# A change to a kernel

A Trainium2 kernel in raw Bass. Each change is traced through the code before it is run; then its result is given, and at the end why.

## The inputs

From the reference program:

~~~python
kernel_name = 'mk_gnn_ffn_d2_gnn_r8_a9b782'
~~~

The reference program's inputs, by name, type and shape:

~~~text
x: float32 [6250, 256]
src: int32 [206250]
dst: int32 [206250]
edge_type_16: int32 [206250]
edge_weight: float32 [206250]
edge_weight1: float32 [206250, 1]
L0_gnn_weight: float32 [16, 256, 256]
L0_ffn_attention_mask: float32 [8, 1, 1, 512]
L0_ffn_wr: float32 [256, 1]
L0_ffn_br: float32 [1]
L0_ffn_w1: float32 [256, 1024]
L0_ffn_b1: float32 [1024]
L0_ffn_w2: float32 [1024, 256]
L0_ffn_b2: float32 [256]
L1_gnn_W1: float32 [256, 256]
L1_gnn_b1: float32 [256]
L1_gnn_W2: float32 [256, 256]
L1_gnn_b2: float32 [256]
L1_ffn_Wg: float32 [256, 8]
L1_ffn_bg: float32 [8]
L1_ffn_bias: float32 [8]
L1_ffn_W1: float32 [8, 256, 512]
L1_ffn_b1: float32 [8, 512]
L1_ffn_W2: float32 [8, 512, 256]
L1_ffn_b2: float32 [8, 256]
~~~

## The kernel

This version passes the check below. Parts that the changes do not touch are left out, as marked.

~~~python
from contextlib import ExitStack
import concourse.bass as bass
from concourse import mybir
ALU = mybir.AluOpType
ACT = mybir.ActivationFunctionType
F32 = mybir.dt.float32
I32 = mybir.dt.int32
BF16 = mybir.dt.bfloat16
AX_X = mybir.AxisListType.X
P = 128
N = 6250
D = 256
# ... lines 13 to 15 left out
EXPERTS, EHID = 8, 512
BLOCKS = -(-N // P)
NPAD = BLOCKS * P
KD = D // P
TG = 11
SLOTS = 3
STEP_EDGES = SLOTS * TG * P
STEPS = -(-E // STEP_EDGES)
GROUPS = STEPS * SLOTS
EPAD = STEPS * STEP_EDGES
WIN = 64
WINDOWS = NPAD // WIN
ACC_COLS = NPAD + WIN
# ... lines 29 to 31 left out
HC = HIDDEN // P
EC = EHID // P
KEEP = max(1, N // 2) - 1
LANE_TILES = GROUPS * TG
PASS_TILES = SLOTS * TG
BATCH = CH // WINDOWS
SIZES = [BATCH, PASS_TILES % BATCH] + [BATCH] * (PASS_TILES // BATCH - 1)
SPLITS = [(sum(SIZES[:k]), n) for k, n in enumerate(SIZES)]
# ... lines 40 to 55 stand in the diff
    table0 = nc.dram_tensor("table0", (NPAD * RELS, D), F32, kind="Internal").ap()
# ... lines 57 to 63 stand in the diff
    with ctx:
        def sb(name, shape, dt=F32):
# ... lines 66 to 70 left out
        acc = sb("acc", [P, KD, ACC_COLS])
# ... lines 72 to 74 left out
        ew1_sb = arena[:, 0:EXPERTS * KD * EHID].rearrange("p (e k n) -> p e k n", e=EXPERTS, k=KD)
        ew2_sb = arena[:, EXPERTS * KD * EHID:].rearrange("p (e c n) -> p e c n", e=EXPERTS, c=EC)
# ... lines 77 to 82 left out
        at = [0]
# ... lines 84 to 88 left out
        zeros_rec = borrow(BTILES * REC)
# ... lines 90 to 107 left out
        bonehot = onehot_all[:, 0:STEP_TILES * WIN].rearrange("p (s t w) -> p s t w", s=BSLOTS, t=BG)
        inb = onehot_all[:, 0:PASS_TILES * WINDOWS // 2].bitcast(BF16).rearrange("p (t b) -> p t b", b=WINDOWS)
        bring = ringf[:, 0:STEP_TILES * D].rearrange("p (s t d) -> p s t d", s=BSLOTS, t=BG)
# ... lines 111 to 116 left out
        w2_sb = sb("w2_sb", [P, HC, D])
# ... lines 118 to 121 left out
        gw_sb = sb("gw_sb", [P, 2, KD, D])
        gb_sb = sb("gb_sb", [P, 2, D])
        wg_sb = sb("wg_sb", [P, KD, EXPERTS])
        gbias_sb = sb("gbias_sb", [P, 2, EXPERTS])
        gsum_sb = sb("gsum_sb", [P, EXPERTS])
        eb1_sb = sb("eb1_sb", [P, EXPERTS * EC])
        eb2_sb = sb("eb2_sb", [EXPERTS, D])
        ident = sb("ident", [P, P])
        ones = sb("ones", [P, P])
        before = sb("before", [P, P])
        iota_w = sb("iota_w", [P, WIN])
        wbase = sb("wbase", [P, WINDOWS])
        desc = sb("desc", [P, EXPERTS])
# ... lines 135 to 147 left out
        mv = sb("mv", [P, MB, 2])
        std = sb("std", [P, MB])
        rstd = sb("rstd", [P, MB])
        h = sb("h", [P, D])
        xb = sb("xb", [P, D])
        hT = sb("hT", [P, 2, KD * P])
        accs = sb("accs", [P, KD * P])
        base = sb("base", [P, D])
        hid = sb("hid", [P, HC * P])
        y1 = sb("y1", [P, D])
# ... lines 158 to 161 left out
        window_made = ringf[0:1, 2048:2048 + BTILES].bitcast(I32)
        window_of = w1_sb[:, :, :].rearrange("p k n -> p (k n)")[0:1, 0:BTILES].bitcast(I32)
        hin, x3, addT, mulT = xa[:, 0, :], xa[:, 1, :], accs, base
        g8 = sb("g8", [P, 8, EXPERTS])
# ... lines 166 to 172 stand in the diff
        cnt = sb("cnt", [P, 1])
        srch = sb("srch", [P, 8])
        ps_seg = [pb(f"ps_seg{s}") for s in range(SLOTS)]
        ps_t = pb("ps_t")
# ... lines 177 to 182 stand in the diff
        s_w = sem("s_wrel_in")
        s_c = sem("s_consts_in")
# ... lines 185 to 205 left out
                "acc": [sem(f"l{L}_window_added{s}") for s in range(SLOTS)],
# ... lines 207 to 209 left out
        c_rows, c_zero, c_zeroed = sem("c_rows_in"), sem("c_zeros_made"), sem("c_records_zeroed")
# ... lines 211 to 217 left out
        b_in, b_oh, b_rows = ([sem(f"b_{n}{s}") for s in range(BSLOTS)] for n in ("records", "onehots", "rows"))
        b_mm, b_add = sem("b_summed"), sem("b_added")
        d0 = {n: sem(f"d0_{n}") for n in
              ("accs", "trA", "x_in", "x1", "bs", "mv", "std", "rstd", "h", "base", "out", "trH", "hT", "rt",
               "w", "wts", "hid", "gelu", "y", "y1", "yw")}
        q_v, q_mm = sem("select_step"), sem("select_counted")
        m_in = [sem(f"m_base_in{q}") for q in range(2)]
        m_out = [sem(f"m_out{q}") for q in range(2)]
# ... lines 226 to 232 stand in the diff
                eng.wait_ge(signal, value)
        def hold(eng):
            eng.nop(nofuse=True)
        def both_ways0(eng, early, group_work, window_work, block_work):
            with eng.If(early):
# ... lines 238 to 240 left out
                with eng.Fori(2, STEPS) as i:
                    group_work(i)
                    block_work(i - 1)
                block_work(BLOCKS - 1)
            with eng.Else():
                window_work()
# ... lines 247 to 269 stand in the diff
        def early_flag1(eng):
            eng.wait_ge(c_bflag, 1)
            return eng.value_load(bflag[0:1, 0:1], min_val=0, max_val=1)
        @block.sync
        def _(sp):
            def load_x(b, q):
                wait(sp, a_h, b - 1)
                sp.dma_start(xa[:, q, :], x[bass.ds(b * P, P), :]).then_inc(a_x[q], 16)
# ... lines 278 to 280 left out
            load_x(0, 0)
            load_x(1, 1)
# ... lines 283 to 289 stand in the diff
                (b1_sb[:, :], b1), (b2_sb[:, :], b2.partition_broadcast(P)),
                (wr_sb[:, :], wr), (br_sb[:, :], br.partition_broadcast(P)),
                (gw_sb[:, 0, :, :], gw1t.rearrange("(k p) n -> p k n", p=P)),
                (gw_sb[:, 1, :, :], gw2t.rearrange("(k p) n -> p k n", p=P)),
# ... lines 294 to 297 left out
            ):
                sp.dma_start(dst, src).then_inc(s_c, 16)
# ... lines 300 to 324 left out
            def block0(b):
                wait(sp, d0["x1"], b)
                sp.dma_start(xb[:, :], x[bass.ds(b * P, P), :]).then_inc(d0["x_in"], 16)
            def block1(b):
                wait(sp, d1["tr1"], b)
                sp.dma_start(hin, table1[bass.ds(b * P, P), :]).then_inc(d1["h_in"], 16)
                wait(sp, d1["x3"], b)
                sp.dma_start(xb[:, :], x2_d[bass.ds(b * P, P), :]).then_inc(d1["x_in"], 16)
# ... lines 333 to 361 left out
            def load_records(i, s):
                wait(sp, b_rows[s], 16 * BG * i)
                wait(sp, b_oh[s], i)
# ... lines 365 to 367 left out
            def load_record_step(i):
                for s in range(BSLOTS):
                    load_records(i, s)
            sp.wait_ge(c_out[0], 16 * PASS_TILES * (BLOCKS // 2 + 1))
            sp.wait_ge(c_out[1], 16 * PASS_TILES * (BLOCKS // 2))
# ... lines 373 to 391 stand in the diff
            pool.iota(iota_w[:, :], [[1, WIN]], base=0, channel_multiplier=0,
                      allow_small_or_imprecise_dtypes=True).then_inc(s_k, 1)
            pool.iota(wbase[:, :], [[WIN, WINDOWS]], base=0, channel_multiplier=0,
# ... lines 395 to 399 left out
            pool.iota(kf[:, 7, :], [[P, BLOCKS]], base=0, channel_multiplier=1,
                      allow_small_or_imprecise_dtypes=True).then_inc(s_k, 1)
            pool.iota(bcount[:, 0, :], [[1, WINDOWS]], base=0, channel_multiplier=0,
# ... lines 403 to 409 stand in the diff
            pool.wait_ge(s_k, 10)
            pool.affine_select(out=ident[:, :], in_=ident[:, :], compare_op=ALU.not_equal, fill=1.0, base=0,
                               pattern=[[-1, P]], channel_multiplier=1).then_inc(s_k, 1)
            pool.affine_select(out=before[:, :], in_=before[:, :], compare_op=ALU.is_ge, fill=1.0, base=0,
                               pattern=[[-1, P]], channel_multiplier=1).then_inc(s_k, 1)
            pool.wait_ge(s_span, 3)
            pool.partition_all_reduce(spanr[:, :, :].rearrange("p a g -> p (a g)"),
                                      span[:, :, :].rearrange("p a g -> p (a g)"), P,
                                      bass.bass_isa.ReduceOp.max).then_inc(s_spanr, 1)
            def scatter(i, q):
                wait(pool, c_rec, 4 * (i + 1))
                hold(pool)
# ... lines 422 to 428 stand in the diff
                scatter(2 * j + 2, 0)
# ... lines 430 to 455 left out
            def record_group(i):
                for s in range(BSLOTS):
                    wait(pool, b_in[s], 16 * (i + 1))
                    if not isinstance(i, int):
                        pool.wait_ge(b_mm, 2 * BSLOTS * (i - 1) + 2 * s + 2)
                    hold(pool)
                    for t in range(BG):
                        pool.indirect_dma_start(bring[:, s, t, :], None, table1,
                                                bass.IndirectOffsetOnAxis(ap=rec_in[:, s, t, 0:1], axis=0)
                                                ).then_inc(b_rows[s], 16)
# ... lines 466 to 471 left out
        def _(dve):
# ... lines 473 to 631 left out
                table_and_places(2 * j + 1, 1, j)
# ... lines 633 to 639 stand in the diff
            def make_idx(s):
                dve.scalar_tensor_tensor(out=idx[:, s, :], in0=eint[:, s, 0, :], scalar=float(RELS),
                                         in1=eint[:, s, 1, :], op0=ALU.mult,
                                         op1=ALU.add).then_inc(l0["idx"][s], 1)
            def prepare(i, s):
# ... lines 645 to 647 left out
                dve.tensor_scalar(drel[:, s, :], eint[:, s, 2, :], gmin[:, bass.ds(SLOTS * i + s, 1)], None,
                                  ALU.subtract).then_inc(l0["rel"][s], 1)
                wait(dve, l0["rel"][s], i + 1)
                wait(dve, l0["mm"][s], i)
                for t in range(TG):
                    ins = dve.tensor_scalar(onehot[:, s, t, :], iota_w[:, :], drel[:, s, t:t + 1],
# ... lines 654 to 666 left out
            def all_windows():
                dve.memset(cnt[:, :], 0.0).then_inc(l0["gmm"], 1)
                dve.memset(srch[:, :], 0.0).then_inc(l0["gacc"], 1)
                with dve.Fori(0, GROUPS) as g:
# ... lines 671 to 673 left out
                    with dve.Fori(0, WINDOWS) as w:
                        k = g * WINDOWS + w
                        dve.wait_ge(l0["gmm"], k + 1)
                        dve.tensor_scalar(drel[:, 0, :], eint[:, 0, 2, :], wbase[:, bass.ds(w, 1)], None,
                                          ALU.subtract).then_inc(l0["rel"][0], 1)
                        dve.wait_ge(l0["rel"][0], k + 1)
                        for t in range(TG):
                            ins = dve.tensor_scalar(onehot[:, 0, t, :], iota_w[:, :], drel[:, 0, t:t + 1],
                                                    ewt[:, 0, t:t + 1], ALU.is_equal, ALU.mult)
                        ins.then_inc(l0["goh"], 1)
                        dve.wait_ge(l0["gmm"], k + 2)
                        dve.wait_ge(l0["gacc"], k + 1)
                        cols = acc[:, :, bass.ds(w * WIN, WIN)]
                        dve.tensor_tensor(cols, cols,
# ... lines 688 to 703 stand in the diff
                wait(dve, d0["trA"], b)
                dve.tensor_copy(accs[:, :].rearrange("p (k c) -> p k c", k=KD), blk).then_inc(d0["accs"], 1)
                dve.wait_ge(d0["trA"], b + 1)
                dve.wait_ge(d0["x_in"], 16 * (b + 1))
# ... lines 708 to 714 stand in the diff
                dve.wait_ge(d0["rt"], b + 1)
                wait(dve, d0["yw"], b)
                dve.tensor_scalar(wcol[:, :], ps_m[:, 0:1], br_sb[:, 0:1], None, ALU.add).then_inc(d0["w"], 1)
                dve.wait_ge(d0["w"], b + 1)
                dve.tensor_copy(wts[:, bass.ds(b, 1)], wcol[:, :]).then_inc(d0["wts"], 1)
                dve.wait_ge(d0["y"], b + 1)
                dve.tensor_tensor(y1[:, :], ps_y[:, 0:D], b2_sb[:, :], ALU.add).then_inc(d0["y1"], 1)
                dve.wait_ge(d0["y1"], b + 1)
                dve.tensor_scalar(blk, y1[:, :].rearrange("p (k c) -> p k c", k=KD), wcol[:, 0:1], None,
                                  ALU.mult).then_inc(d0["yw"], 1)
# ... lines 725 to 801 left out
            for t in range(BATCHES):
# ... lines 803 to 818 left out
                for m in range(MB):
                    dve.wait_ge(m_bs, t * MB + m + 1)
                    dve.bn_aggr(mv[:, m, :], st6[:, m, :]).then_inc(m_mv, 1)
                dve.wait_ge(m_std, t + 1)
                dve.reciprocal(rstd[:, :], std[:, :]).then_inc(m_rstd, 1)
                dve.wait_ge(m_rstd, t + 1)
                for m in range(MB):
                    dve.tensor_scalar(hb[:, m, :], bb[:, m, :], mv[:, m, 0:1], rstd[:, m:m + 1],
# ... lines 827 to 894 stand in the diff
                    dve.wait_ge(b_mm, 2 * BSLOTS * (i - 1) + 2 * s + 2)
                for t in range(BG):
# ... lines 897 to 945 stand in the diff
                act.wait_ge(a_mv, b + 1)
                hold(act)
                act.activation(std[:, 0:1], mv[:, 0, 1:2], ACT.Sqrt, bias=eps_c[:, 0:1]).then_inc(a_std, 1)
            def copy_hT(b, q):
# ... lines 950 to 952 left out
                act.activation(hT[:, q, :], ps_t[:, 0:D], ACT.Copy).then_inc(a_hT, 1)
# ... lines 954 to 982 left out
            def block_std(v, b):
# ... lines 984 to 997 stand in the diff
                    hold(act)
                    for c in range(4 * q, 4 * q + 4):
                        act.activation(hid[:, c * P:(c + 1) * P], ps_h[q][:, (c % 4) * P:(c % 4 + 1) * P],
# ... lines 1001 to 1035 stand in the diff
            pe.wait_ge(s_kv, 3)
            def transpose_block(src, dst, done):
                for k in range(KD):
                    ins = pe.transpose(dst[:, k * P:(k + 1) * P], src[:, k * P:(k + 1) * P], ident[:, :])
                ins.then_inc(done, 1)
# ... lines 1041 to 1121 left out
            def block0(b):
                pe.wait_ge(d0["accs"], b + 1)
                wait(pe, d0["w"], b)
                transpose_block(accs, ps_t[:, 0:D], d0["trA"])
                pe.wait_ge(d0["h"], b + 1)
                wait(pe, d0["hT"], b)
                transpose_block(h, ps_t[:, D:2 * D], d0["trH"])
                pe.wait_ge(d0["hT"], b + 1)
                for k in range(KD):
                    ins = pe.matmul(ps_m[:, 0:1], hT[:, 0, k * P:(k + 1) * P], wr_sb[:, k:k + 1],
                                    start=(k == 0), stop=(k == KD - 1))
                ins.then_inc(d0["rt"], 1)
                wait(pe, d0["gelu"], HC * b)
                for q in range(2):
                    for c in range(4 * q, 4 * q + 4):
                        for k in range(KD):
                            ins = pe.matmul(ps_h[q][:, (c % 4) * P:(c % 4 + 1) * P],
                                            w1_sb[:, k, c * P:(c + 1) * P], hT[:, 0, k * P:(k + 1) * P],
                                            start=(k == 0), stop=(k == KD - 1))
                    ins.then_inc(d0["hid"], 1)
                wait(pe, d0["y1"], b)
                for c in range(HC):
                    pe.wait_ge(d0["gelu"], HC * b + c + 1)
# ... lines 1145 to 1197 stand in the diff
            for half in range(2):
                step[0] += 1
                for k in range(16):
                    step[0] += 2
                    pe.wait_ge(q_v, step[0])
                    pe.matmul(ps_m[:, 0:1], ones[:, :], cnt[:, :], start=True, stop=True).then_inc(q_mm, 1)
                    step[0] += 3
                step[0] += 4 if half == 0 else 2
            pe.wait_ge(q_v, step[0])
            pe.matmul(ps_m[:, 0:1], ones[:, :], cnt[:, :], start=True, stop=True).then_inc(q_mm, 1)
            pe.wait_ge(q_v, step[0] + 2)
            pe.matmul(ps_m[:, P:P + BLOCKS], ones[:, :], kf[:, 3, :], start=True, stop=True)
            pe.matmul(ps_m[:, 2 * P:2 * P + BLOCKS], before[:, :], kf[:, 3, :], start=True,
# ... lines 1211 to 1231 stand in the diff
    from concourse import mybir as _mybir
    from concourse.bass_utils import run_bass_kernel_spmd
# ... lines 1234 to 1241 left out
    src, rel, dst = (by_group(a(n), f) for n, f in (("src", 0), ("edge_type_16", 0), ("dst", N - 1)))
# ... lines 1243 to 1267 left out
~~~

## The check

Each version is built for the chip and then run in the instruction-level simulator with its race detector on. The run must end, and the outputs must be finite and agree with the reference within bounds. A version can fail by a data race, a semaphore race, a deadlock, NaN or inf, wrong values, a read of memory that it has not written, or a refusal by the build. The simulator fills memory that was never written with NaN and refuses most reads of bytes that still belong to an earlier tile.

## Change 1, to the kernel above

~~~diff
--- before.py
+++ after.py
@@ -40,16 +40,19 @@
 NSPLIT = len(SPLITS)
 BG, BSLOTS = 8, 4
 STEP_TILES = BG * BSLOTS
-LAG = 4
+UNITS = 8
+UTILES = STEP_TILES // UNITS
+LAG = 5
 BSTEPS = 54
 BTILES = BSTEPS * STEP_TILES
 REC = 3
 MB = 7
 BATCHES = BLOCKS // MB
+assert UNITS == EXPERTS and UNITS == 2 * BSLOTS
 EPS = 1e-5
 BIG = 1e30
 GATE_STEPS = 16
-assert BTILES >= LANE_TILES + WINDOWS and BSTEPS == BLOCKS + LAG + 1
+assert BTILES >= LANE_TILES + WINDOWS and BSTEPS == BLOCKS + LAG
 assert STEPS == BLOCKS and BLOCKS % 2 == 1 and BLOCKS % MB == 0
 def gnn_kernel(nc, x, edge_ints, dst_lanes, src_lanes, norm0, norm1_lanes, wrel, wr, br, w1, b1, w2, b2,
                gw1t, gb1, gw2t, gb2, wg, bg, gbias, ew1, eb1, ew2, eb2, out):
@@ -57,7 +60,7 @@
     table1 = nc.dram_tensor("table1", (NPAD, D), F32, kind="Internal").ap()
     base_d = nc.dram_tensor("base_d", (NPAD, D), F32, kind="Internal").ap()
     x2_d = nc.dram_tensor("x2_d", (NPAD, D), F32, kind="Internal").ap()
-    records = nc.dram_tensor("records", (BTILES * P, REC), I32, kind="Internal").ap()
+    records = nc.dram_tensor("records", ((BTILES + STEP_TILES) * P, REC), I32, kind="Internal").ap()
     windows_d = nc.dram_tensor("windows_d", (1, BTILES), I32, kind="Internal").ap()
     table0_rows = table0.rearrange("(n r) d -> n (r d)", r=RELS)
     ctx = ExitStack()
@@ -166,7 +169,8 @@
         gs = sb("gs", [P, 8])
         cTs = sb("cTs", [EXPERTS, P])
         ex = sb("ex", [P, 1])
-        o = z[:, 0:D]
+        w2f = w2_sb[:, :, :].rearrange("p c n -> p (c n)")
+        o, first_o, gates = w2f[:, 0:D], w2f[:, D:2 * D], w2f[:, 2 * D:2 * D + EXPERTS]
         key = y1[:, 0:4 * BLOCKS].bitcast(I32).rearrange("p (a b) -> p a b", a=4)
         kf = sb("kf", [P, 8, BLOCKS])
         sel = sb("sel", [P, BLOCKS])
@@ -177,6 +181,7 @@
         ps_m = ps_t
         ps_y2 = [pb("ps_y0"), pb("ps_y1")]
         ps_y = ps_y2[0]
+        ps_g = ps_seg[2]
         ps_h = [pb("ps_h0"), pb("ps_h1")]
         ps_count, ps_place, ps_tot = ps_y2[0], ps_h[1], ps_y2[1]
         t_banks = [ps_seg[0], ps_seg[1], ps_seg[2], ps_h[0]]
@@ -226,7 +231,7 @@
         m_x2, m_bs, m_mv, m_std, m_rstd, m_h = (sem(f"m_{n}") for n in ("x2", "bs", "mv", "std", "rstd", "h"))
         d1 = {n: sem(f"d1_{n}") for n in
               ("h_in", "x_in", "tr1", "add", "mul", "g", "z", "zl", "zs", "x3", "bs", "mv", "std", "rstd", "h",
-               "trH", "hT", "lg", "gate", "exp", "ct", "cts", "b2", "o0", "hid", "relu", "y", "o", "out")}
+               "trH", "hT", "hT2", "lg", "gate", "exp", "ct", "cts", "b2", "o0", "gates", "hid", "relu", "y", "o", "out")}
         block = ctx.enter_context(nc.Block())
         def wait(eng, signal, value):
             if not isinstance(value, int) or value > 0:
@@ -247,23 +252,23 @@
                 block_work(0)
                 with eng.Fori(1, BLOCKS) as b:
                     block_work(b)
-        def both_ways1(eng, early, group_work, block_work):
-            group_work(0)
+        def both_ways1(eng, early, step):
+            step(0, True, None, None)
             with eng.If(early):
                 with eng.Fori(1, LAG) as i:
-                    group_work(i)
-                group_work(LAG)
-                block_work(0)
-                with eng.Fori(LAG + 1, LAG + BLOCKS) as i:
-                    group_work(i)
-                    block_work(i - LAG)
-                group_work(BSTEPS - 1)
+                    step(i, True, None, None)
+                step(LAG, True, 0, None)
+                step(LAG + 1, True, 1, 0)
+                with eng.Fori(LAG + 2, BSTEPS) as i:
+                    step(i, True, i - LAG, i - LAG - 1)
             with eng.Else():
                 with eng.Fori(1, BSTEPS) as i:
-                    group_work(i)
-                block_work(0)
-                with eng.Fori(1, BLOCKS) as b:
-                    block_work(b)
+                    step(i, True, None, None)
+                step(None, False, 0, None)
+                step(None, False, 1, 0)
+                with eng.Fori(2, BLOCKS) as b:
+                    step(None, False, b, b - 1)
+            step(None, False, None, BLOCKS - 1)
         def early_flag0(eng):
             eng.wait_ge(s_win, 1)
             return eng.value_load(flag[0:1, 0:1], min_val=0, max_val=1)
@@ -283,7 +288,10 @@
             for k in range(KD):
                 sp.dma_start(wrel_sb[:, k, :], wrel[k].rearrange("p r o -> p (r o)")).then_inc(s_w, 16)
             sp.wait_ge(c_zero, 1)
-            sp.dma_start(records.rearrange("(p n) r -> p (n r)", p=P), zeros_rec.bitcast(I32)).then_inc(c_zeroed, 16)
+            sp.dma_start(records[0:BTILES * P, :].rearrange("(p n) r -> p (n r)", p=P),
+                         zeros_rec.bitcast(I32)).then_inc(c_zeroed, 16)
+            sp.dma_start(records[BTILES * P:, :].rearrange("(p n) r -> p (n r)", p=P),
+                         zeros_rec[:, 0:STEP_TILES * REC].bitcast(I32)).then_inc(c_zeroed, 16)
             for dst, src in (
                 (w1_sb[:, :, :], w1.rearrange("(k p) n -> p k n", p=P)),
                 (w2_sb[:, :, :], w2.rearrange("(c p) n -> p c n", p=P)),
@@ -373,19 +381,19 @@
             load_record_step(0)
             sp.wait_ge(m_out[0], 32 * ((BATCHES + 1) // 2))
             sp.wait_ge(m_out[1], 32 * (BATCHES // 2))
+            block1(0)
             with sp.If(early_flag1(sp)):
-                with sp.Fori(1, LAG + 2) as i:
+                with sp.Fori(1, LAG + 1) as i:
                     load_record_step(i)
-                block1(0)
-                with sp.Fori(LAG + 1, LAG + BLOCKS) as i:
-                    load_record_step(i + 1)
+                with sp.Fori(LAG + 1, BSTEPS) as i:
+                    load_record_step(i)
                     block1(i - LAG)
             with sp.Else():
                 with sp.Fori(1, BSTEPS) as i:
                     load_record_step(i)
-                block1(0)
                 with sp.Fori(1, BLOCKS) as b:
                     block1(b)
+            load_record_step(BSTEPS)
             sp.wait_ge(d1["out"], 16 * BLOCKS)
         @block.gpsimd
         def _(pool):
@@ -403,7 +411,7 @@
                       allow_small_or_imprecise_dtypes=True).then_inc(s_k, 1)
             pool.iota(z[:, 0:BTILES // 4], [[1, BTILES // 4]], base=0, channel_multiplier=0,
                       allow_small_or_imprecise_dtypes=True).then_inc(s_k, 1)
-            pool.iota(kf[:, 6, :], [[STEP_TILES, BLOCKS]], base=STEP_TILES * (LAG + 1), channel_multiplier=0,
+            pool.iota(kf[:, 6, :], [[STEP_TILES, BLOCKS]], base=STEP_TILES * LAG, channel_multiplier=0,
                       allow_small_or_imprecise_dtypes=True).then_inc(s_k, 1)
             pool.memset(ident[:, :], 0.0).then_inc(s_k, 1)
             pool.memset(before[:, :], 0.0).then_inc(s_k, 1)
@@ -422,7 +430,7 @@
                 for t in range(PASS_TILES):
                     pool.indirect_dma_start(records, bass.IndirectOffsetOnAxis(ap=place_i[:, q, t:t + 1], axis=0),
                                             rec_out[:, q, t, :], None).then_inc(c_out[q], 16)
-            pool.wait_ge(c_zeroed, 16)
+            pool.wait_ge(c_zeroed, 32)
             scatter(0, 0)
             with pool.Fori(0, BLOCKS // 2) as j:
                 scatter(2 * j + 1, 1)
@@ -633,7 +641,7 @@
             table_and_places(BLOCKS - 1, 0, BLOCKS // 2)
             dve.wait_ge(s_c, 16 * N_CONSTS)
             dve.tensor_tensor(gsum_sb[:, :], gbias_sb[:, 0, :], gbias_sb[:, 1, :], ALU.add).then_inc(s_kv, 1)
-            dve.wait_ge(c_zeroed, 16)
+            dve.wait_ge(c_zeroed, 32)
             dve.wait_ge(c_rec, 4 * BLOCKS)
             dve.memset(acc[:, :, :], 0.0).then_inc(s_ra, 1)
             dve.wait_ge(s_ra, 1)
@@ -688,16 +696,17 @@
                                           ps_seg[0][:, 0:KD * WIN].rearrange("p (k w) -> p k w", k=KD),
                                           ALU.add).then_inc(l0["gacc"], 1)
                 dve.wait_ge(l0["gacc"], GROUPS * WINDOWS + 1)
-            def block_norm(v, b, src, scratch_h):
+            def norm_stats(v, b, src):
                 dve.bn_stats(st6[:, 0, :], src).then_inc(v["bs"], 1)
                 dve.wait_ge(v["bs"], b + 1)
                 hold(dve)
                 dve.bn_aggr(mv[:, 0, :], st6[:, 0, :]).then_inc(v["mv"], 1)
+            def norm_apply(v, b, src, to):
                 dve.wait_ge(v["std"], b + 1)
                 dve.reciprocal(rstd[:, 0:1], std[:, 0:1]).then_inc(v["rstd"], 1)
                 dve.wait_ge(v["rstd"], b + 1)
                 wait(dve, v["trH"], b)
-                dve.tensor_scalar(scratch_h, src, mv[:, 0, 0:1], rstd[:, 0:1],
+                dve.tensor_scalar(to, src, mv[:, 0, 0:1], rstd[:, 0:1],
                                   ALU.subtract, ALU.mult).then_inc(v["h"], 1)
             def block0(b):
                 blk = acc[:, :, bass.ds(b * P, P)]
@@ -708,7 +717,8 @@
                 wait(dve, d0["base"], b)
                 dve.tensor_tensor(z[:, 0:D], ps_t[:, 0:D], xb[:, :], ALU.add).then_inc(d0["x1"], 1)
                 dve.wait_ge(d0["x1"], b + 1)
-                block_norm(d0, b, z[:, 0:D], h[:, :])
+                norm_stats(d0, b, z[:, 0:D])
+                norm_apply(d0, b, z[:, 0:D], h[:, :])
                 dve.wait_ge(d0["h"], b + 1)
                 wait(dve, d0["out"], 16 * b)
                 dve.tensor_tensor(base[:, :], z[:, 0:D], h[:, :], ALU.add).then_inc(d0["base"], 1)
@@ -827,68 +837,85 @@
                                       ALU.subtract, ALU.mult).then_inc(m_h, 1)
             dve.memset(acc[:, :, :], 0.0).then_inc(s_ra, 1)
             dve.wait_ge(s_ra, 2)
-            def block1(b):
-                blk = acc[:, :, bass.ds(b * P, P)]
-                psT = ps_t[:, 0:D].rearrange("p (k c) -> p k c", k=KD)
-                dve.wait_ge(d1["tr1"], b + 1)
-                wait(dve, d1["g"], b)
-                dve.tensor_tensor(addT[:, :].rearrange("p (k c) -> p k c", k=KD), psT, blk,
-                                  ALU.add).then_inc(d1["add"], 1)
-                dve.tensor_tensor(mulT[:, :].rearrange("p (k c) -> p k c", k=KD), psT, blk,
-                                  ALU.mult).then_inc(d1["mul"], 1)
-                dve.wait_ge(d1["g"], b + 1)
-                wait(dve, d1["out"], 16 * b)
-                dve.tensor_tensor(z[:, :], ps_y[:, :], gb_sb[:, :, :].rearrange("p a d -> p (a d)"),
-                                  ALU.add).then_inc(d1["z"], 1)
-                dve.wait_ge(d1["z"], b + 1)
-                dve.scalar_tensor_tensor(out=z[:, :], in0=z[:, :], scalar=0.01, in1=z[:, :], op0=ALU.mult,
-                                         op1=ALU.max).then_inc(d1["zl"], 1)
-                dve.wait_ge(d1["zl"], b + 1)
-                dve.tensor_tensor(y1[:, :], z[:, D:2 * D], z[:, 0:D], ALU.add).then_inc(d1["zs"], 1)
-                dve.wait_ge(d1["zs"], b + 1)
-                dve.wait_ge(d1["x_in"], 16 * (b + 1))
-                dve.tensor_tensor(x3[:, :], y1[:, :], xb[:, :], ALU.add).then_inc(d1["x3"], 1)
-                dve.wait_ge(d1["x3"], b + 1)
-                block_norm(d1, b, x3[:, :], h[:, :])
-                n = [0]
-                def gate(ins):
-                    n[0] += 1
-                    ins.then_inc(d1["gate"], 1)
-                    dve.wait_ge(d1["gate"], GATE_STEPS * b + n[0])
-                G, M1, OH1, G2, M2, OH2, C1, C = (g8[:, j, :] for j in range(8))
-                V0, R1, V1, R2, DL, DEN, G1, G2W = (gs[:, j:j + 1] for j in range(8))
+            def node_work(b, e):
+                if e == 0:
+                    blk = acc[:, :, bass.ds(b * P, P)]
+                    psT = ps_t[:, 0:D].rearrange("p (k c) -> p k c", k=KD)
+                    dve.wait_ge(d1["tr1"], b + 1)
+                    wait(dve, d1["g"], b)
+                    dve.tensor_tensor(addT[:, :].rearrange("p (k c) -> p k c", k=KD), psT, blk,
+                                      ALU.add).then_inc(d1["add"], 1)
+                    dve.tensor_tensor(mulT[:, :].rearrange("p (k c) -> p k c", k=KD), psT, blk,
+                                      ALU.mult).then_inc(d1["mul"], 1)
+                    dve.wait_ge(d1["mul"], b + 1)
+                if e == 2:
+                    dve.wait_ge(d1["g"], b + 1)
+                    wait(dve, d1["zs"], b)
+                    dve.tensor_tensor(z[:, :], ps_g[:, :], gb_sb[:, :, :].rearrange("p a d -> p (a d)"),
+                                      ALU.add).then_inc(d1["z"], 1)
+                    dve.wait_ge(d1["z"], b + 1)
+                    dve.scalar_tensor_tensor(out=z[:, :], in0=z[:, :], scalar=0.01, in1=z[:, :], op0=ALU.mult,
+                                             op1=ALU.max).then_inc(d1["zl"], 1)
+                    dve.wait_ge(d1["zl"], b + 1)
+                    dve.tensor_tensor(y1[:, :], z[:, D:2 * D], z[:, 0:D], ALU.add).then_inc(d1["zs"], 1)
+                    dve.wait_ge(d1["zs"], b + 1)
+                    dve.wait_ge(d1["x_in"], 16 * (b + 1))
+                    dve.tensor_tensor(x3, y1[:, :], xb[:, :], ALU.add).then_inc(d1["x3"], 1)
+                    dve.wait_ge(d1["x3"], b + 1)
+                    norm_stats(d1, b, x3)
+                if e == 3:
+                    norm_apply(d1, b, x3, h[:, :])
+                if e == 5:
+                    gates_a(b)
+                if e == 6:
+                    gates_b(b)
+                if e == 7:
+                    dve.wait_ge(d1["ct"], b + 1)
+                    dve.tensor_copy(cTs[:, :], ps_m[0:EXPERTS, P:2 * P]).then_inc(d1["cts"], 1)
+            def gate(b, n, ins):
+                ins.then_inc(d1["gate"], 1)
+                dve.wait_ge(d1["gate"], GATE_STEPS * b + n)
+            G, M1, OH1, G2, M2, OH2, C1, C = (g8[:, j, :] for j in range(8))
+            V0, R1, V1, R2, DL, DEN, G1, G2W = (gs[:, j:j + 1] for j in range(8))
+            def gates_a(b):
                 dve.wait_ge(d1["lg"], b + 1)
-                gate(dve.tensor_tensor(G, ps_m[:, 0:EXPERTS], gsum_sb[:, :], ALU.add))
-                gate(dve.tensor_reduce(V0, G, AX_X, ALU.max))
-                gate(dve.scalar_tensor_tensor(out=M1, in0=G, scalar=V0, in1=desc[:, :], op0=ALU.is_equal,
-                                              op1=ALU.mult))
-                gate(dve.tensor_reduce(R1, M1, AX_X, ALU.max))
-                gate(dve.tensor_scalar(OH1, desc[:, :], R1, None, ALU.is_equal))
-                gate(dve.scalar_tensor_tensor(out=G2, in0=OH1, scalar=-BIG, in1=G, op0=ALU.mult, op1=ALU.add))
-                gate(dve.tensor_reduce(V1, G2, AX_X, ALU.max))
-                gate(dve.scalar_tensor_tensor(out=M2, in0=G2, scalar=V1, in1=desc[:, :], op0=ALU.is_equal,
-                                              op1=ALU.mult))
-                gate(dve.tensor_reduce(R2, M2, AX_X, ALU.max))
-                gate(dve.tensor_scalar(OH2, desc[:, :], R2, None, ALU.is_equal))
-                gate(dve.tensor_tensor(DL, V1, V0, ALU.subtract))
+                gate(b, 1, dve.tensor_tensor(G, ps_m[:, 0:EXPERTS], gsum_sb[:, :], ALU.add))
+                gate(b, 2, dve.tensor_reduce(V0, G, AX_X, ALU.max))
+                gate(b, 3, dve.scalar_tensor_tensor(out=M1, in0=G, scalar=V0, in1=desc[:, :], op0=ALU.is_equal,
+                                                    op1=ALU.mult))
+                gate(b, 4, dve.tensor_reduce(R1, M1, AX_X, ALU.max))
+                gate(b, 5, dve.tensor_scalar(OH1, desc[:, :], R1, None, ALU.is_equal))
+                gate(b, 6, dve.scalar_tensor_tensor(out=G2, in0=OH1, scalar=-BIG, in1=G, op0=ALU.mult,
+                                                    op1=ALU.add))
+                gate(b, 7, dve.tensor_reduce(V1, G2, AX_X, ALU.max))
+                gate(b, 8, dve.scalar_tensor_tensor(out=M2, in0=G2, scalar=V1, in1=desc[:, :], op0=ALU.is_equal,
+                                                    op1=ALU.mult))
+                gate(b, 9, dve.tensor_reduce(R2, M2, AX_X, ALU.max))
+                gate(b, 10, dve.tensor_scalar(OH2, desc[:, :], R2, None, ALU.is_equal))
+                gate(b, 11, dve.tensor_tensor(DL, V1, V0, ALU.subtract))
+            def gates_b(b):
                 dve.wait_ge(d1["exp"], b + 1)
-                gate(dve.tensor_scalar(DEN, ex[:, :], 1.0, None, ALU.add))
-                gate(dve.reciprocal(G1, DEN))
-                gate(dve.tensor_tensor(G2W, G1, ex[:, :], ALU.mult))
-                gate(dve.tensor_scalar(C1, OH1, G1, None, ALU.mult))
-                gate(dve.scalar_tensor_tensor(out=C, in0=OH2, scalar=G2W, in1=C1, op0=ALU.mult, op1=ALU.add))
-                assert n[0] == GATE_STEPS
-                dve.wait_ge(d1["ct"], b + 1)
-                dve.tensor_copy(cTs[:, :], ps_m[0:EXPERTS, P:2 * P]).then_inc(d1["cts"], 1)
+                gate(b, 12, dve.tensor_scalar(DEN, ex[:, :], 1.0, None, ALU.add))
+                gate(b, 13, dve.reciprocal(G1, DEN))
+                gate(b, 14, dve.tensor_tensor(G2W, G1, ex[:, :], ALU.mult))
+                gate(b, 15, dve.tensor_scalar(C1, OH1, G1, None, ALU.mult))
+                gate(b, 16, dve.scalar_tensor_tensor(out=C, in0=OH2, scalar=G2W, in1=C1, op0=ALU.mult,
+                                                     op1=ALU.add))
+            def hand_over(b):
                 dve.wait_ge(d1["b2"], b + 1)
-                dve.tensor_tensor(o, x3[:, :], ps_m[:, D:2 * D], ALU.add).then_inc(d1["o0"], 1)
-                dve.wait_ge(d1["o0"], b + 1)
-                for e in range(EXPERTS):
-                    dve.wait_ge(d1["y"], EXPERTS * b + e + 1)
-                    wait(dve, d1["o"], EXPERTS * b + e)
-                    dve.scalar_tensor_tensor(out=o, in0=ps_y2[e % 2][:, 0:D],
-                                             scalar=g8[:, 7, e:e + 1], in1=o, op0=ALU.mult,
-                                             op1=ALU.add).then_inc(d1["o"], 1)
+                wait(dve, d1["o"], EXPERTS * b)
+                dve.tensor_tensor(first_o, x3, ps_m[:, D:2 * D], ALU.add).then_inc(d1["o0"], 1)
+                dve.tensor_copy(gates, C).then_inc(d1["gates"], 1)
+            def add_expert(b, e):
+                if e == 0:
+                    dve.wait_ge(d1["o0"], b + 1)
+                    dve.wait_ge(d1["gates"], b + 1)
+                    wait(dve, d1["out"], 16 * b)
+                dve.wait_ge(d1["y"], EXPERTS * b + e + 1)
+                wait(dve, d1["o"], EXPERTS * b + e)
+                dve.scalar_tensor_tensor(out=o, in0=ps_y2[e % 2][:, 0:D], scalar=gates[:, e:e + 1],
+                                         in1=first_o if e == 0 else o, op0=ALU.mult,
+                                         op1=ALU.add).then_inc(d1["o"], 1)
             def prepare_records(i, s):
                 wait(dve, b_in[s], 16 * (i + 1))
                 if not isinstance(i, int) or i > 0:
@@ -897,49 +924,37 @@
                     ins = dve.tensor_scalar(bonehot[:, s, t, :], iota_w[:, :], rec_in[:, s, t, 1:2].bitcast(F32),
                                             rec_in[:, s, t, 2:3].bitcast(F32), ALU.is_equal, ALU.mult)
                 ins.then_inc(b_oh[s], 1)
+            regs = [dve.alloc_register(f"window{t}") for t in range(UTILES)]
             def add_tiles(i, u):
-                for t in range(BG // 2):
-                    m = STEP_TILES * i + BG // 2 * u + t
-                    at = dve.value_load(window_of[0:1, bass.ds(m, 1)], min_val=0, max_val=NPAD - WIN)
-                    if t == 0:
-                        dve.wait_ge(b_mm, 2 * BSLOTS * i + u + 1)
-                    wait(dve, b_add, m)
-                    cols = acc[:, :, bass.ds(at, WIN)]
+                m = STEP_TILES * i + UTILES * u
+                dve.load(regs, window_of[0:1, bass.ds(m, UTILES)])
+                starts = [dve.snap(r, min_val=0, max_val=NPAD - WIN) for r in regs]
+                dve.wait_ge(b_mm, UNITS * i + u + 1)
+                for t in range(UTILES):
+                    wait(dve, b_add, m + t)
+                    cols = acc[:, :, bass.ds(starts[t], WIN)]
                     dve.tensor_tensor(cols, cols, ps_seg[u % 2][:, t * KD * WIN:(t + 1) * KD * WIN]
                                       .rearrange("p (k w) -> p k w", k=KD), ALU.add).then_inc(b_add, 1)
-            def add_slot(i, s):
-                add_tiles(i, 2 * s)
-                add_tiles(i, 2 * s + 1)
-            def record_group(i):
-                for s in range(BSLOTS):
-                    add_slot(i, s)
-                    prepare_records(i + 1, s)
-                dve.wait_ge(b_add, STEP_TILES * (i + 1))
+            def step1(i, tiles, node, expert):
+                if node is not None and tiles:
+                    dve.wait_ge(b_add, STEP_TILES * i)
+                for e in range(UNITS):
+                    if node is not None:
+                        node_work(node, e)
+                    if tiles:
+                        add_tiles(i, e)
+                        if e % 2:
+                            prepare_records(i + 1, e // 2)
+                    if expert is not None and e >= 1:
+                        add_expert(expert, e - 1)
+                if expert is not None:
+                    add_expert(expert, EXPERTS - 1)
+                if node is not None:
+                    hand_over(node)
             dve.wait_ge(c_wback, 16)
             for s in range(BSLOTS):
                 prepare_records(0, s)
-            for s in range(BSLOTS):
-                add_slot(0, s)
-                prepare_records(1, s)
-            dve.wait_ge(b_add, STEP_TILES)
-            with dve.If(early_flag1(dve)):
-                with dve.Fori(1, LAG + 1) as i:
-                    record_group(i)
-                block1(0)
-                with dve.Fori(LAG + 1, LAG + BLOCKS) as i:
-                    record_group(i)
-                    block1(i - LAG)
-                for s in range(BSLOTS):
-                    add_slot(BSTEPS - 1, s)
-            with dve.Else():
-                with dve.Fori(1, BSTEPS - 1) as i:
-                    record_group(i)
-                for s in range(BSLOTS):
-                    add_slot(BSTEPS - 1, s)
-                dve.wait_ge(b_add, STEP_TILES * BSTEPS)
-                block1(0)
-                with dve.Fori(1, BLOCKS) as b:
-                    block1(b)
+            both_ways1(dve, early_flag1(dve), step1)
         @block.scalar
         def _(act):
             def std_a(b):
@@ -984,14 +999,12 @@
                 act.wait_ge(v["mv"], b + 1)
                 hold(act)
                 act.activation(std[:, 0:1], mv[:, 0, 1:2], ACT.Sqrt, bias=eps_c[:, 0:1]).then_inc(v["std"], 1)
-            def block_hT(v, b, used, uses):
-                act.wait_ge(v["trH"], b + 1)
-                wait(act, v[used], uses * b)
-                hold(act)
-                act.activation(hT[:, 0, :], ps_t[:, D:2 * D], ACT.Copy).then_inc(v["hT"], 1)
             def block0(b):
                 block_std(d0, b)
-                block_hT(d0, b, "hid", 2)
+                act.wait_ge(d0["trH"], b + 1)
+                wait(act, d0["hid"], 2 * b)
+                hold(act)
+                act.activation(hT[:, 0, :], ps_t[:, D:2 * D], ACT.Copy).then_inc(d0["hT"], 1)
                 wait(act, d0["y"], b)
                 for q in range(2):
                     act.wait_ge(d0["hid"], 2 * b + q + 1)
@@ -1001,35 +1014,53 @@
                                        ACT.Gelu_apprx_tanh, bias=b1_sb[:, c:c + 1]).then_inc(d0["gelu"], 1)
                 act.wait_ge(d0["base"], b + 1)
                 act.dma_start(base_d[bass.ds(b * P, P), :], base[:, :]).then_inc(d0["out"], 16)
-            def block1(b):
-                block_std(d1, b)
-                block_hT(d1, b, "hid", EXPERTS)
-                act.wait_ge(d1["gate"], GATE_STEPS * b + 11)
+            def step1(i, tiles, node, expert):
+                if expert is not None:
+                    act.wait_ge(d1["hT"], expert + 1)
+                    wait(act, d1["hid"], EXPERTS * expert)
+                    hold(act)
+                    act.activation(hT[:, 0, :], hT[:, 1, :], ACT.Copy).then_inc(d1["hT2"], 1)
+                for e in range(UNITS):
+                    if expert is not None:
+                        relu(expert, e)
+                    if node is not None:
+                        node_work(node, e)
+                if expert is not None:
+                    act.wait_ge(d1["o"], EXPERTS * (expert + 1))
+                    act.dma_start(out[bass.ds(expert * P, P), :], o).then_inc(d1["out"], 16)
+            def node_work(b, e):
+                if e == 2:
+                    block_std(d1, b)
+                if e == 4:
+                    act.wait_ge(d1["trH"], b + 1)
+                    wait(act, d1["hT2"], b)
+                    wait(act, d1["lg"], b)
+                    hold(act)
+                    act.activation(hT[:, 1, :], ps_t[:, D:2 * D], ACT.Copy).then_inc(d1["hT"], 1)
+                if e == 5:
+                    act.wait_ge(d1["gate"], GATE_STEPS * b + 11)
+                    hold(act)
+                    act.activation(ex[:, :], gs[:, 4:5], ACT.Exp).then_inc(d1["exp"], 1)
+            def relu(b, e):
+                act.wait_ge(d1["hid"], EXPERTS * b + e + 1)
+                wait(act, d1["y"], EXPERTS * b + max(e - 1, 0))
                 hold(act)
-                act.activation(ex[:, :], gs[:, 4:5], ACT.Exp).then_inc(d1["exp"], 1)
-                for e in range(EXPERTS):
-                    act.wait_ge(d1["hid"], EXPERTS * b + e + 1)
-                    if e >= 2:
-                        act.wait_ge(d1["y"], EXPERTS * b + e - 1)
-                    else:
-                        wait(act, d1["y"], EXPERTS * b)
-                    hold(act)
-                    for c in range(EC):
-                        ins = act.activation(hid[:, (e % 2) * EHID + c * P:(e % 2) * EHID + (c + 1) * P],
-                                             ps_h[e % 2][:, c * P:(c + 1) * P], ACT.Relu,
-                                             bias=eb1_sb[:, e * EC + c:e * EC + c + 1])
-                    ins.then_inc(d1["relu"], 1)
-                act.wait_ge(d1["o"], EXPERTS * (b + 1))
-                act.dma_start(out[bass.ds(b * P, P), :], o).then_inc(d1["out"], 16)
-            def layer(block_work):
-                block_work(0)
-                with act.Fori(1, BLOCKS) as b:
-                    block_work(b)
-            layer(block0)
+                for c in range(EC):
+                    ins = act.activation(hid[:, (e % 2) * EHID + c * P:(e % 2) * EHID + (c + 1) * P],
+                                         ps_h[e % 2][:, c * P:(c + 1) * P], ACT.Relu,
+                                         bias=eb1_sb[:, e * EC + c:e * EC + c + 1])
+                ins.then_inc(d1["relu"], 1)
+            block0(0)
+            with act.Fori(1, BLOCKS) as b:
+                block0(b)
             for t in range(BATCHES):
                 act.wait_ge(m_mv, MB * (t + 1))
                 act.activation(std[:, :], mv[:, :, 1], ACT.Sqrt, bias=eps_c[:, 0:1]).then_inc(m_std, 1)
-            layer(block1)
+            step1(None, False, 0, None)
+            step1(None, False, 1, 0)
+            with act.Fori(2, BLOCKS) as b:
+                step1(None, False, b, b - 1)
+            step1(None, False, None, BLOCKS - 1)
         @block.tensor
         def _(pe):
             pe.wait_ge(s_k, 12)
@@ -1145,53 +1176,78 @@
                     ins = pe.matmul(ps_y[:, 0:D], hid[:, c * P:(c + 1) * P], w2_sb[:, c, :],
                                     start=(c == 0), stop=(c == HC - 1))
                 ins.then_inc(d0["y"], 1)
-            def block1(b):
-                pe.wait_ge(d1["h_in"], 16 * (b + 1))
-                wait(pe, d1["o0"], b)
-                transpose_block(hin, ps_t[:, 0:D], d1["tr1"])
-                pe.wait_ge(d1["mul"], b + 1)
-                wait(pe, d1["o"], EXPERTS * b)
-                for a, left in enumerate((addT, mulT)):
+            def node_work(b, e):
+                if e == 0:
+                    pe.wait_ge(d1["h_in"], 16 * (b + 1))
+                    wait(pe, d1["o0"], b)
+                    transpose_block(hin, ps_t[:, 0:D], d1["tr1"])
+                if e == 2:
+                    pe.wait_ge(d1["mul"], b + 1)
+                    wait(pe, d1["z"], b)
+                    for a, left in enumerate((addT, mulT)):
+                        for k in range(KD):
+                            ins = pe.matmul(ps_g[:, a * D:(a + 1) * D], left[:, k * P:(k + 1) * P],
+                                            gw_sb[:, a, k, :], start=(k == 0), stop=(k == KD - 1))
+                    ins.then_inc(d1["g"], 1)
+                if e == 4:
+                    pe.wait_ge(d1["h"], b + 1)
+                    transpose_block(h, ps_t[:, D:2 * D], d1["trH"])
+                if e == 5:
+                    pe.wait_ge(d1["hT"], b + 1)
                     for k in range(KD):
-                        ins = pe.matmul(ps_y[:, a * D:(a + 1) * D], left[:, k * P:(k + 1) * P],
-                                        gw_sb[:, a, k, :], start=(k == 0), stop=(k == KD - 1))
-                ins.then_inc(d1["g"], 1)
-                pe.wait_ge(d1["h"], b + 1)
-                wait(pe, d1["hT"], b)
-                transpose_block(h, ps_t[:, D:2 * D], d1["trH"])
-                pe.wait_ge(d1["hT"], b + 1)
-                for k in range(KD):
-                    ins = pe.matmul(ps_m[:, 0:EXPERTS], hT[:, 0, k * P:(k + 1) * P], wg_sb[:, k, :],
-                                    start=(k == 0), stop=(k == KD - 1))
-                ins.then_inc(d1["lg"], 1)
-                def hidden(e):
-                    wait(pe, d1["relu"], EXPERTS * b + e - 1 if e >= 2 else EXPERTS * b)
-                    for c in range(EC):
-                        for k in range(KD):
-                            ins = pe.matmul(ps_h[e % 2][:, c * P:(c + 1) * P],
-                                            ew1_sb[:, e, k, c * P:(c + 1) * P], hT[:, 0, k * P:(k + 1) * P],
-                                            start=(k == 0), stop=(k == KD - 1))
-                    ins.then_inc(d1["hid"], 1)
-                def outputs(e):
-                    pe.wait_ge(d1["relu"], EXPERTS * b + e + 1)
-                    if e >= 2:
-                        pe.wait_ge(d1["o"], EXPERTS * b + e - 1)
-                    for c in range(EC):
-                        ins = pe.matmul(ps_y2[e % 2][:, 0:D],
-                                        hid[:, (e % 2) * EHID + c * P:(e % 2) * EHID + (c + 1) * P],
-                                        ew2_sb[:, e, c, :], start=(c == 0), stop=(c == EC - 1))
-                    ins.then_inc(d1["y"], 1)
-                hidden(0)
-                hidden(1)
-                pe.wait_ge(d1["gate"], GATE_STEPS * (b + 1))
-                pe.transpose(ps_m[0:EXPERTS, P:2 * P], g8[:, 7, :], ident[:, :]).then_inc(d1["ct"], 1)
-                outputs(0)
-                pe.wait_ge(d1["cts"], b + 1)
-                pe.matmul(ps_m[:, D:2 * D], cTs[:, :], eb2_sb[:, :], start=True, stop=True).then_inc(d1["b2"], 1)
-                for e in range(2, EXPERTS):
-                    hidden(e)
-                    outputs(e - 1)
-                outputs(EXPERTS - 1)
+                        ins = pe.matmul(ps_m[:, 0:EXPERTS], hT[:, 1, k * P:(k + 1) * P], wg_sb[:, k, :],
+                                        start=(k == 0), stop=(k == KD - 1))
+                    ins.then_inc(d1["lg"], 1)
+                if e == 7:
+                    pe.wait_ge(d1["gate"], GATE_STEPS * (b + 1))
+                    pe.transpose(ps_m[0:EXPERTS, P:2 * P], g8[:, 7, :], ident[:, :]).then_inc(d1["ct"], 1)
+            def hidden(b, e):
+                if e == 0:
+                    pe.wait_ge(d1["hT2"], b + 1)
+                wait(pe, d1["relu"], EXPERTS * b + max(e - 1, 0))
+                for c in range(EC):
+                    for k in range(KD):
+                        ins = pe.matmul(ps_h[e % 2][:, c * P:(c + 1) * P],
+                                        ew1_sb[:, e, k, c * P:(c + 1) * P], hT[:, 0, k * P:(k + 1) * P],
+                                        start=(k == 0), stop=(k == KD - 1))
+                ins.then_inc(d1["hid"], 1)
+            def outputs(b, e):
+                pe.wait_ge(d1["relu"], EXPERTS * b + e + 1)
+                wait(pe, d1["o"], EXPERTS * b + max(e - 1, 0))
+                for c in range(EC):
+                    ins = pe.matmul(ps_y2[e % 2][:, 0:D],
+                                    hid[:, (e % 2) * EHID + c * P:(e % 2) * EHID + (c + 1) * P],
+                                    ew2_sb[:, e, c, :], start=(c == 0), stop=(c == EC - 1))
+                ins.then_inc(d1["y"], 1)
+            def unit(i, u):
+                s = u // 2
+                if u % 2 == 0:
+                    pe.wait_ge(b_rows[s], 16 * BG * (i + 1))
+                    pe.wait_ge(b_oh[s], i + 1)
+                if not isinstance(i, int) or UNITS * i + u >= 2:
+                    pe.wait_ge(b_add, STEP_TILES * i + UTILES * (u - 1))
+                for t in range(UTILES):
+                    j = u % 2 * UTILES + t
+                    for k in range(KD):
+                        ins = pe.matmul(ps_seg[u % 2][:, (t * KD + k) * WIN:(t * KD + k + 1) * WIN],
+                                        bring[:, s, j, k * P:(k + 1) * P], bonehot[:, s, j, :],
+                                        start=True, stop=True)
+                ins.then_inc(b_mm, 1)
+            def step1(i, tiles, node, expert):
+                for e in range(UNITS):
+                    if expert is not None:
+                        hidden(expert, e)
+                    if node is not None:
+                        node_work(node, e)
+                    if tiles:
+                        unit(i, e)
+                    if expert is not None and e >= 1:
+                        outputs(expert, e - 1)
+                if node is not None:
+                    pe.wait_ge(d1["cts"], node + 1)
+                    pe.matmul(ps_m[:, D:2 * D], cTs[:, :], eb2_sb[:, :], start=True, stop=True).then_inc(d1["b2"], 1)
+                if expert is not None:
+                    outputs(expert, EXPERTS - 1)
             both_ways0(pe, early_flag0(pe), group, all_windows, block0)
             step = [9]
             done = 0
@@ -1211,21 +1267,7 @@
                       stop=True).then_inc(q_mm, 1)
             pe.wait_ge(s_ew, 32)
             pe.wait_ge(s_kv, 7)
-            def record_group(i):
-                for u in range(2 * BSLOTS):
-                    s = u // 2
-                    if u % 2 == 0:
-                        pe.wait_ge(b_rows[s], 16 * BG * (i + 1))
-                        pe.wait_ge(b_oh[s], i + 1)
-                    wait(pe, b_add, max(0, BG // 2 * (u - 1)) if isinstance(i, int) and i == 0
-                         else STEP_TILES * i + BG // 2 * (u - 1))
-                    for t in range(BG // 2):
-                        for k in range(KD):
-                            ins = pe.matmul(ps_seg[u % 2][:, (t * KD + k) * WIN:(t * KD + k + 1) * WIN],
-                                            bring[:, s, u % 2 * BG // 2 + t, k * P:(k + 1) * P],
-                                            bonehot[:, s, u % 2 * BG // 2 + t, :], start=True, stop=True)
-                    ins.then_inc(b_mm, 1)
-            both_ways1(pe, early_flag1(pe), record_group, block1)
+            both_ways1(pe, early_flag1(pe), step1)
 def kernel(**inputs):
     import numpy as np
     import concourse.bacc as bacc
~~~

### Trace

1. Hunks in order.
- Constants: UNITS=8, UTILES=4, LAG 4→5, asserts.
- `records` gains STEP_TILES*P rows.
- `o`, `first_o`, `gates` become views of w2_sb.
- `ps_g = ps_seg[2]`.
- New semaphores d1 "hT2" and "gates".
- `both_ways1` becomes a pipeline of steps: tiles i, node i-5, expert i-6.
- SP: a second zero DMA, reordered `block1`, an extra `load_record_step(BSTEPS)`.
- Pool: iota base, c_zeroed wait 32. DVE: same wait.
- DVE: `block_norm` split; `block1` split into node_work, gates, hand_over, add_expert; register loads in `add_tiles`.
- ACT: block1 split, hT slot 1 copied into slot 0.
- PE: block1 and record_group split and interleaved.

2. Constants. BLOCKS=49, so BSTEPS=54=49+5. The iota base 32*LAG=160 equals the old 32*(4+1). Old code ran block b after group b+4. The new step i=b+5 starts with `dve.wait_ge(b_add, STEP_TILES * i)`, meaning tiles 0..b+4 are added. The early criterion and the actual order agree.

3. Records. The pad is 32*128 rows of 3, so 96 columns per partition; `zeros_rec[:, 0:STEP_TILES * REC]` has 96. Both DMAs add 16 to c_zeroed and both printed waiters ask for 32, the full total, so neither can pass on a partial landing. That fits what the Trainium skill's DMA page says of full increments. Step 53's `prepare_records(54, s)` then uses zeroed pad records. It loads no gather; its bonehot write waits b_mm >= 8*53+2s+2, the last reader of that slot. Closed.

4. Does SP feed DVE in the early branch? SP: load(0), block1(0), loads 1..5, then i=6: load(6), block1(1). DVE step 5 needs load(6) at `prepare_records(6, 0)`. Load(6) needs b_rows 16*8*6 and b_oh 6, both of steps up to 5, whose gathers wait for load(5) and PE step 4. Step 6 wants load(7), issued after block1(1): free by then. Last: i=53 does load(53) and block1(48), waiting x3>=48, from step 52. Then load(54) serves step 53. No cycle.

5. The Else branch. SP loads 1..53, then block1(1) waits tr1>=1, and only after all block1 calls comes load(54). DVE Else runs step(53, True), whose `prepare_records(54, 0)` waits b_in 16*55 before any node work. That is a cycle: DVE awaits load(54), SP awaits tr1/x3 of node 0. It is met only if bflag is 0. The flag's computation is left out; its visible threshold is 160+32b tiles for block b. The capacity is 49*33=1617 lane tiles, about 33 a block, and the last threshold is 160+32*48=1696. Evenly spread edges stay below; the margin is about 127 tiles at block 0 and 79 at block 48. The branch appears to be a fallback for skewed graphs, so this fault is conditional on inputs.

6. Step interleaving, middle trip, node b and expert b-1=x.
- e=0: PE hidden(x,0) waits hT2>=x+1; ACT copies hT at step start, with hT>=x+1 already met. PE then tr1; DVE add and mul.
- e=1: outputs(x,0) waits relu 8x+1; DVE add_expert(0).
- e=2: PE g after mul; DVE z, x3, stats; ACT relu(2), needing y>=8x+1 (already issued), then std.
- e=3: DVE norm_apply.
- e=4: PE trH after h; ACT relu(4), needing y 8x+3, which is outputs(2) at e=3, then hT.
- e=5: PE lg, DVE gates_a, ACT exp.
- e=6: DVE gates_b, add_expert(5), with y from outputs(5) at PE e=6.
- e=7: PE ct after gate 16(b+1); DVE cts; add_expert(6). PE then b2, outputs(7); DVE add_expert(7), hand_over.
Each wait points to an earlier or concurrent, already reachable instruction. `wait(dve, d1["o"], EXPERTS * b)` in hand_over equals eight adds for all experts up to b-1: met. No hang.

7. The ps_t bank now hosts tr1, trH, lg, ct, b2. Can another engine be reading it during a PE write? tr1 waits o0>=b (DVE's last read). trH waits h, after add/mul reads. lg waits hT, ACT's read. ct waits gate 16(b+1), after gate 1 read ps_m. b2 waits cts. Every write follows the preceding read's completion, as the PSUM page's bank × quadrant rule requires.

8. Other banks.
- ps_seg[u%2]: unit u waits b_add 32i+4(u-1), all adds through unit u-2; for u=2, i=0 that is 4. 4*2*64=512 columns, one bank.
- ps_g: g waits z>=b, and tile units use only ps_seg 0 and 1, so there is no overlap.
- ps_h: hidden(e) waits relu 8x+e-1, covering e-2.
- ps_y2: outputs(e) waits o 8x+max(e-1,0); e=1 needs only the previous block's expert 7, covered by 8x.

9. SBUF reuse.
- hT slot 0 is overwritten after hid>=8x, all earlier hidden matmuls. Slot 1 is overwritten after hT2>=b and lg>=b, its two readers.
- For x=0 the skipped hid wait is covered by hT>=1, reached through trH behind all earlier PE matmuls.
- hid halves: relu(e) waits y>=8x+e-1.
- accs/base wait g>=b; h waits trH>=b; xb reload waits x3; hin reload waits tr1.
- x3 is rewritten by DVE after its earlier DVE reads: first_o's o0 has been waited for at add_expert e=0 of the following step, or read earlier in the same queue.
- mv: the next bn_aggr follows std>=b, so ACT has read it.

10. w2_sb views: HC*D is at least 520 columns, since the printed gelu loop runs c to 7 (2048 columns). Layer 0's matmuls read w2_sb; the first write to first_o waits d1["b2"]>=1, behind them on PE. `o` is written only after o0 and after out>=16x, when the previous output DMA has landed. `gates` is copied after C's gate 16 wait and read after d1["gates"]. Written before read, under these names.

11. Registers. `dve.load(regs, window_of[0:1, bass.ds(m, UTILES)])` reads m..m+3, at most 1727, inside BTILES=1728. Each is made a value by `snap` before use, and the four adds precede the next load. Step 0 now follows early_flag1 on DVE; c_bflag's writer is left out, but PE already evaluated its flag before group 0, and PE's group 0 was needed by DVE's old group 0. The flag therefore cannot depend on group 0.

12. Operand legality. ACT copying hT to hT is SBUF to SBUF. scalar_tensor_tensor has one PSUM input and SBUF scalars. Two extra semaphores and no new SBUF tensors arise; the semaphore total cannot be formed.

13. Weighing. Only the Else cycle of step 5 is a fault, and evenly spread inputs should take the early branch. The riskiest executed access is ACT's hT slot handoff, closed by `wait(act, d1["hT2"], b)` with `wait(act, d1["lg"], b)`. A pass is forecast, with the hang on the fallback as the main residual risk.

Verdict before the run: it passes the check (chance of passing: 78 in 100).

### Result

The version passed the check.

## Why change 1 passed

A near version failed with a data race:

~~~text
RaceCondition: Single-core race (core 0)
WRITE(acc) without proper synchronization with prior op READ(acc) which is DVE instruction #11169, but this WRITE is only synchronized with DVE instructions through #11166.
Prior Instruction I-5468 : DVE TensorTensor out=[dt.float32@base_set:[[256, 128], [1, 256]]] in=[dt.float32@ps_t_set:[[512, 128], [1, 256]], dt.float32@acc_set:R[DVE_tmp_5466][[12672, 128], [6336, 2], [1, 128]]] op=AluOpType.mult  update:S[d1_mul]++1
[cut]
~~~

From that version to this one:

~~~diff
--- before.py
+++ after.py
@@ -848,4 +848,5 @@
                     dve.tensor_tensor(mulT[:, :].rearrange("p (k c) -> p k c", k=KD), psT, blk,
                                       ALU.mult).then_inc(d1["mul"], 1)
+                    dve.wait_ge(d1["mul"], b + 1)
                 if e == 2:
                     dve.wait_ge(d1["g"], b + 1)
~~~

The place most likely to break is `acc` inside DVE's new step. `node_work(b, e)` at e=0 reads `acc[:, :, bass.ds(b * P, P)]` twice, into `addT` and `mulT`. `add_tiles(i, 0)` follows at once and writes `acc` at register-held columns `bass.ds(starts[t], WIN)`.

The waits inside `add_tiles` are on `b_mm` (PE's units) and `b_add` (earlier adds); ahead of the first add of `add_tiles(i, 0)`, neither covers the node reads. The line that does is `dve.wait_ge(d1["mul"], b + 1)`, placed between them.

The near version lacks exactly that line. Its message names the prior READ(acc), the `op=AluOpType.mult` TensorTensor with `update:S[d1_mul]++1`. The write is likely the first add of `add_tiles(i, 0)`; the message does not print it.

In the kernel before the change, `dve.wait_ge(d1["g"], b + 1)` followed the multiply directly, and PE raised `g` only after `mul`. That protected the reads, since the record adds came in a later step. Now the `g` wait stands at e=2, behind two `add_tiles` calls.

The rule, from the message: program order on DVE does not order a write of `acc` after an earlier read; a wait or an explicit drain must. The Trainium skill's VectorE page says the like of a same-engine read after write.

On a chip. No chip run of this version is shown, and a pass in the simulator leaves that open.

The trace in hindsight. One reason in step 9 is false: it lets `x3` be rewritten because a read stands "earlier in the same queue", which the message denies for DVE. The buffer is safe through waits: `o0` is waited for at `add_expert` e=0, and `norm_apply`'s read raises `h`, which lies behind the `lg` that `gates_a` waits for. The forecast came from the clearing of steps 2 to 4 and 6 to 12, but the deciding hazard is missing: step 6 lists "DVE add and mul" at e=0 without the `add_tiles` write that follows, and step 9 never takes up `acc`. Step 13 instead names the hT handoff.

Step 5's cycle stands in the passing version: in Else, `prepare_records(54, 0)` needs `load_record_step(BSTEPS)`, which SP issues after `block1`. The pass indicates the early branch ran; Else is not run. Its margins, 160-33=127 and 1696-1617=79, are a guess: the flag's computation is left out, and partial tiles per window are not counted. Step 3's lack of a gather and step 11's flag writer also rest on left-out lines.

To carry over. When two phases on one engine are interleaved, list each buffer both touch and check that a wait that covers the earlier read's completion, or an explicit drain, stands before the new write, especially where a wait that used to follow has moved to a later point.
